# A change to a kernel

A Trainium2 kernel in raw Bass. Each change is traced through the code before it is run; then its result is given, and at the end why.

## The inputs

The reference program's inputs, by name, type and shape:

~~~text
x: float32 [128, 64, 256]
cond_2048: float32 [128, 512]
itok_S_0_1023: int32 [64]
mask_BxS_ik0: int32 [128, 64]
L0_cond_norm_scale: float32 [256]
L0_cond_norm_bias: float32 [256]
L0_cond_Wq: float32 [256, 256]
L0_cond_bq: float32 [256]
L0_cond_Wk: float32 [256, 256]
L0_cond_bk: float32 [256]
L0_cond_Wv: float32 [256, 256]
L0_cond_bv: float32 [256]
L0_cond_film_emb_W: float32 [512, 512]
L0_cond_film_emb_b: float32 [512]
L0_cond_film_norm_scale: float32 [256]
L0_cond_film_norm_bias: float32 [256]
L0_cond_film_out_W: float32 [256, 256]
L0_cond_film_out_b: float32 [256]
L1_cond_W_ada: float32 [512, 768]
L1_cond_b_ada: float32 [768]
L1_cond_gamma: float32 [256]
L1_cond_beta: float32 [256]
L1_cond_W_in: float32 [256, 1024]
L1_cond_conv_w: float32 [512, 1, 4]
L1_cond_conv_b: float32 [512]
L1_cond_W_xp: float32 [512, 96]
L1_cond_W_dt: float32 [64, 512]
L1_cond_b_dt: float32 [512]
L1_cond_A_log: float32 [512, 16]
L1_cond_D_param: float32 [512]
L1_cond_W_out: float32 [512, 256]
~~~

## The kernel

This version passes the check below. Parts that the changes do not touch are left out, as marked.

~~~python
from contextlib import ExitStack
import concourse.bass as bass
from concourse import mybir
ALU = mybir.AluOpType
ACT = mybir.ActivationFunctionType
AX = mybir.AxisListType
F32 = mybir.dt.float32
I32 = mybir.dt.int32
P = 128
BATCH, STEPS, D = 128, 64, 256
COND = 512
HEADS = 16
DH = D // HEADS
FB = D // P
TILES = BATCH * STEPS // P
SEQS = P // STEPS
DI, DS, DTR, TAPS = 512, 16, 64, 4
CB = DI // P
KC = COND // P
T = 4
CHUNKS = STEPS // T
TOK = T * P
ITEMS = DS * T
GROUP = 4
HALF = T // 2
BLOCK = GROUP * HALF
BLOCKS = ITEMS // BLOCK
HTOK = HALF * P
DECAY_BANKS = 4
ON_SCALAR = (1, 3, 5, 16, 26, 36, 45, 47, 49, 51, 53, 55, 57, 59, 61, 63)
RING = 8
LAG = 5
EPS = 1e-5
XRING = 10
AHEAD = 2
MRING = 4
STAGES = 8
FIN = 8
def build(nc, x, cond, itok, mask, norm_scale, norm_bias, Wq, bq, Wk, bk, Wv, bv,
# ... lines 40 to 43 left out
    resid = nc.dram_tensor("resid", (BATCH * STEPS, D), F32, kind="Internal").ap()
    normed = nc.dram_tensor("normed", (BATCH * STEPS, D), F32, kind="Internal").ap()
    ssm_out = nc.dram_tensor("ssm_out", (BATCH, STEPS, D), F32, kind="Internal").ap()
    resid_seq = resid.rearrange("(b t) f -> b t f", t=STEPS)
    normed_seq = normed.rearrange("(b t) f -> b t f", t=STEPS)
    with ExitStack() as ctx:
        def sem(name):
            return ctx.enter_context(nc.semaphore(name))
        def sb(name, shape, stack=ctx, dt=F32):
            return stack.enter_context(nc.sbuf_tensor(name, shape, dt))
        ident = sb("ident", [P, P])
        ones_row = sb("ones_row", [1, P])
        order = sb("order", [1, STEPS], dt=I32)
        w_in = sb("w_in", [P, FB, 2 * DI])
        w_xp = sb("w_xp", [P, CB, DTR + 2 * DS])
        w_dt = sb("w_dt", [P, DI])
        eye_sum = sb("eye_sum", [P, 2 * DS])
        w_out = sb("w_out", [P, CB, D])
        d_diag = sb("d_diag", [P, CB, P])
        decay_rate = sb("decay_rate", [P, CB, DS])
        taps = sb("taps", [P, CB, TAPS])
        col = sb("col", [P, 32])
        conv_bias, dt_bias, d_col = (col[:, 4 * i:4 * i + 4] for i in range(3))
        ns_col, nb_col, bk_col, fns_col, fnb_col = (col[:, 12 + 2 * i:14 + 2 * i] for i in range(5))
        fb_col = col[:, 22:26]
        mod_scale = sb("mod_scale", [P, D])
        mod_shift = sb("mod_shift", [P, D])
        mod_gate = sb("mod_gate", [P, D])
        attn_mem = ExitStack()
        xt = sb("xt", [P, XRING, D], attn_mem)
        w_qv = sb("w_qv", [P, FB, 2 * D], attn_mem)
        w_k = sb("w_k", [P, FB, D], attn_mem)
        w_fo = sb("w_fo", [P, FB, D], attn_mem)
        b_qv = sb("b_qv", [P, 2 * D], attn_mem)
        b_fo = sb("b_fo", [P, D], attn_mem)
        qv = sb("qv", [P, 2 * D], attn_mem)
        b_mod = sb("b_mod", [1, 3 * D], attn_mem)
# ... lines 81 to 128 left out
        xs, dtT, dtx, zs = ([None, None] for _ in range(4))
# ... lines 130 to 147 left out
        bank = [ctx.enter_context(nc.psum_tensor(f"bank{i}", [P, 512], F32)) for i in range(8)]
        b_xT, b_qvp, b_kT, b_kq, b_at, b_y, b_ynT, b_fo_ps = bank
        y_bank = bank[0:HALF]
# ... lines 151 to 162 left out
        s_pe = sem("tensor_setup")
        s_step = sem("vector_setup_steps")
# ... lines 165 to 170 left out
        S = {n: sem(n) for n in names}
# ... lines 172 to 174 left out
        def apart(eng):
            eng.sem_inc(s_apart, 1)
        def later(eng, s, tile, need=1):
            eng.wait_ge(s, tile + need)
        def reuse(eng, s, tile, slots):
            if tile >= slots:
                eng.wait_ge(s, tile + (1 - slots))
        def attention_iterations(eng, iteration):
            for j in range(TILES + STAGES - 1):
                iteration(j, [s for s in range(STAGES) if 0 <= j - s < TILES])
        s_xg = sem("rows_gathered")
        s_side_filled = sem("side_filled")
        s_side_moved = [sem(f"side_moved{i}") for i in range(2)]
# ... lines 188 to 191 left out
        s_tap0 = sem("conv_first_tap")
        s_xs, s_zs = sem("xs_ready"), sem("zs_ready")
        s_softexp, s_dt = sem("softplus_steps"), sem("dt_ready")
        s_dtxT = sem("dt_times_x")
# ... lines 196 to 201 left out
        s_summed = sem("scaled_state_summed")
        s_skip = sem("skip_term_added")
        s_gated = sem("y_gated")
        s_yo = sem("y_rows_ready")
        s_y_out = [sem(f"y_rows_stored{i}") for i in range(2)]
        s_prep = sem("mamba_constants")
        s_prep_a = sem("mamba_constants_scalar")
        s_fin_r = sem("final_resid_loaded")
        s_fin_y = [sem(f"final_y_loaded{i}") for i in range(STEPS // FIN)]
        s_sum = sem("final_sum")
        s_out = sem("out_stored")
        B1, B2, B3 = ITEMS, 2 * ITEMS, 3 * ITEMS
        def at(start, *slots):
            return tuple(start + s for s in slots)
        SLOTS = {"dtr": at(B1, 12, 14), "out1": at(B3, 9, 10, 11), "dt0": at(B1, 17), "z0": at(B1, 18, 19),
                 "bcT": at(B1, 20, 21), "dt1": at(B1, 22), "bc": at(B1, 24, 25), "z1": at(B1, 26, 27),
                 "dt2": at(B1, 28), "z2": at(B1, 30, 31), "dt3": at(B1, 32), "z3": at(B1, 34, 35),
                 "h0": at(0, 37), "h1": at(0, 39), "u0": at(0, 41, 43), "u1": at(0, 45, 47), "u2": at(0, 49, 51),
                 "u3": at(0, 53, 55), "out0": at(B2, 61, 62, 63),
                 "x0": at(B1, 57), "x1": at(B1, 59), "x2": at(B2, 2), "x3": at(B2, 5)}
        POOL_TAPS = [(m, k) for m in range(CB) for k in range(TAPS - 1)]
        POOL_TAP_SLOTS = at(45, *range(2 * len(POOL_TAPS)))
        SILU = B1 + 7
        MOVE_AFTER = {"dtr": 2, "bcT": 2}
        MODULATE, CARRY, LN = at(0, 14, 18), B1 + 9, B1 + 37
        SOFTPLUS = at(B1, *range(39, 39 + 2 * CB))
        ROWS = {"out1": B3 + 12, "out0": B3 + 0}
        BODIES = range(-2, CHUNKS + 1)
        def chunk_at(c, i, position):
            k = c + 2 - position // ITEMS
            return k if position % ITEMS == i and 0 <= k < CHUNKS else None
        SEQUENCE, COMPLETED = {}, {}
        for c in BODIES:
            for i in range(ITEMS):
                for job in SLOTS:
                    first, last = chunk_at(c, i, SLOTS[job][0]), chunk_at(c, i, SLOTS[job][-1])
                    if first is not None:
                        SEQUENCE[job, first] = len(SEQUENCE)
                    if last is not None:
                        COMPLETED[job, last] = len(COMPLETED)
        def side_turn(k, job):
            return SEQUENCE[job, k] % 2, SEQUENCE[job, k] // 2
        def side_of(k, job):
            return side_bank[side_turn(k, job)[0]]
        def filled(eng, k, job):
            eng.wait_ge(s_side_filled, COMPLETED[job, k] + 1)
        def moved(eng, k, job):
            b, turn = side_turn(k, job)
            eng.wait_ge(s_side_moved[b], turn + 1)
        def side_free(eng, k, job):
            b, turn = side_turn(k, job)
            if turn > 0:
                eng.wait_ge(s_side_moved[b], turn)
        def reached(eng, s, value):
            if value > 0:
                eng.wait_ge(s, value)
        def scanned(c):
            return 0 <= c < CHUNKS
        def item_of(i):
            block, k = i // BLOCK, i % BLOCK
            return block % (DS // GROUP) * GROUP + k % GROUP, block // (DS // GROUP) * HALF + k // GROUP
        def index_of(n, t):
            return (t // HALF * (DS // GROUP) + n // GROUP) * BLOCK + t % HALF * GROUP + n % GROUP
        def state_of(n, t):
            return fresh[:, n % GROUP, :] if t % HALF == 0 else state[:, n, :]
        def scalings(on_scalar, i):
            return sum((k in ON_SCALAR) == on_scalar for k in range(i))
        def scaled_item(eng, c, i):
            if i < 0:
                c, i = c - 1, i + ITEMS
            if c < 0:
                return
            on_scalar = i in ON_SCALAR
            eng.wait_ge(s_scaled_a if on_scalar else s_scaled_p,
                        c * scalings(on_scalar, ITEMS) + scalings(on_scalar, i) + 1)
        def scaling(eng, c, i):
            n, t = item_of(i)
            if scalings(i in ON_SCALAR, i) == 0:
                moved(eng, c, "bc")
            eng.wait_ge(s_state, c * ITEMS + i + 1)
            reached(eng, s_summed, c * ITEMS + i + 1 - RING)
            return scaled[:, i % RING, :], state_of(n, t), bc[:, c % 2, t, DS + n:DS + n + 1]
        def attention_over(eng):
            for q in range(2):
                eng.wait_ge(s_x1_out[q], 16 * TILES // 2 + 16)
                eng.wait_ge(s_xh_out[q], 16 * TILES // 2 + 16)
        def mamba_sync(sp):
            attention_over(sp)
            sp.wait_ge(s_step, 5)
            def gather(c):
                for t in range(T):
                    row = sp.value_load(order[0:1, bass.ds(c * T + t, 1)], min_val=0, max_val=STEPS - 1)
                    sp.dma_start(xg[:, t:t + 1, :], normed_seq[:, bass.ds(row, 1), :]).then_inc(s_xg, 16)
            gather(0)
            def store_rows(c, q):
                sp.wait_ge(s_yo, c * 2 + q + 1)
                apart(sp)
                sp.dma_start(ssm_out[:, bass.ds(c * T + 2 * q, 2), :], yo[:, q, :, :]).then_inc(s_y_out[q], 16)
            def prefetch_resid():
                sp.wait_ge(s_state, (CHUNKS - 1) * ITEMS)
                sp.wait_ge(s_summed, (CHUNKS - 1) * ITEMS)
                moved(sp, CHUNKS - 1, "x3")
                for g in range(STEPS // FIN):
                    sp.dma_start(fin_r[:, g * FIN:(g + 1) * FIN, :], resid_seq[:, g * FIN:(g + 1) * FIN, :])\
                        .then_inc(s_fin_r, 16)
# ... lines 307 to 319 left out
        def final_rows(eng, first):
            for q in range(2):
                eng.wait_ge(s_y_out[q], 16 * CHUNKS + 16)
            for g in range(first, STEPS // FIN, 2):
                for t in range(g * FIN, (g + 1) * FIN):
                    row = eng.value_load(order[0:1, t:t + 1], min_val=0, max_val=STEPS - 1)
                    eng.dma_start(fin_y[:, t:t + 1, :], ssm_out[:, bass.ds(row, 1), :]).then_inc(s_fin_y[g], 16)
            for g in range(first, STEPS // FIN, 2):
                eng.wait_ge(s_sum, g + 1)
                eng.dma_start(out[:, g * FIN:(g + 1) * FIN, :], fin_r[:, g * FIN:(g + 1) * FIN, :]).then_inc(s_out, 16)
        def mamba_gpsimd(gp):
            attention_over(gp)
            gp.memset(raw[:, :, 0:(TAPS - 1) * P], 0.0).then_inc(s_carried, 1)
            def modulate(c, step):
                if step == 0:
                    gp.wait_ge(s_xg, (c + 1) * 16 * T)
                    gp.tensor_tensor(xg[:, :, :], xg[:, :, :], mod_scale[:, None, :].to_broadcast([P, T, D]),
                                     ALU.mult).then_inc(s_modulated, 1)
                else:
                    gp.wait_ge(s_modulated, c * 2 + 1)
                    gp.tensor_tensor(xg[:, :, :], xg[:, :, :], mod_shift[:, None, :].to_broadcast([P, T, D]),
                                     ALU.add).then_inc(s_modulated, 1)
            def scale_state(c, i):
                dst, h, cn = scaling(gp, c, i)
                apart(gp)
                gp.tensor_scalar(dst, h, cn, 1.0, ALU.mult, ALU.mult).then_inc(s_scaled_p, 1)
            def add_tap(k, which, step):
                m, j = POOL_TAPS[which]
                done = k * len(POOL_TAPS) + which
                x = xs[k % 2][:, m, :]
                if step == 0:
# ... lines 351 to 354 left out
                    gp.tensor_scalar(tap[:, :], raw[:, m, j * P:j * P + TOK], taps[:, m, j:j + 1], 1.0,
                                     ALU.mult, ALU.mult).then_inc(s_tapmul, 1)
                else:
                    gp.wait_ge(s_tapmul, done + 1)
                    gp.tensor_tensor(x, x, tap[:, :], ALU.add).then_inc(s_tapadd, 1)
            def softplus_times_x(k, m, step):
                v = dtT[k % 2][:, m, :]
                if step == 0:
                    gp.wait_ge(s_softexp, (k + 1) * (CB + 1))
                    gp.tensor_tensor(v, v, tmp[:, m, :], ALU.add).then_inc(s_dt, 1)
                else:
                    gp.wait_ge(s_dt, k * CB + m + 1)
                    gp.tensor_tensor(tmp[:, m, :], v, xs[k % 2][:, m, :], ALU.mult).then_inc(s_dtxT, 1)
            def carry(k):
                gp.wait_ge(s_tapadd, (k + 1) * len(POOL_TAPS))
                apart(gp)
                gp.tensor_copy(raw[:, :, 0:(TAPS - 1) * P], raw[:, :, TOK:TOK + (TAPS - 1) * P])\
                    .then_inc(s_carried, 1)
            def slot(c, i):
                if scanned(c) and i not in ON_SCALAR:
                    scale_state(c, i)
                for step, position in enumerate(POOL_TAP_SLOTS):
                    k = chunk_at(c, i, position)
                    if k is not None:
                        add_tap(k, step // 2, step % 2)
                k = chunk_at(c, i, CARRY)
                if k is not None:
                    carry(k)
                for step, position in enumerate(MODULATE):
                    k = chunk_at(c, i, position)
                    if k is not None:
                        modulate(k, step)
                for step, position in enumerate(SOFTPLUS):
                    k = chunk_at(c, i, position)
                    if k is not None:
                        softplus_times_x(k, step // 2, step % 2)
            for c in BODIES:
                for i in range(ITEMS):
                    slot(c, i)
        def mamba_tensor(pe):
            attention_over(pe)
            pe.wait_ge(s_prep, 1)
            def turn_decay(c, i):
                n, t = item_of(i)
                pe.wait_ge(s_decay, (c * BLOCKS + i // BLOCK) * GROUP * CB + n % GROUP * CB + CB)
                reached(pe, s_state, c * ITEMS + i + 1 - DECAY_BANKS)
                for m in range(CB):
                    mm = pe.transpose(dec_bank[i % DECAY_BANKS][:, m * P:(m + 1) * P],
                                      decay[:, i // BLOCK % 2, n % GROUP, m, t % HALF * P:(t % HALF + 1) * P],
                                      ident[:, :])
                mm.then_inc(s_turned, 1)
            def sum_state(c, i):
                n, t = item_of(i)
                scaled_item(pe, c, i)
                for m in range(CB):
                    mm = pe.matmul(y_bank[t % HALF][:, m * P:(m + 1) * P], scaled[:, i % RING, m * P:(m + 1) * P],
                                   ident[:, :], is_transpose=True, start=False, stop=(n == DS - 1),
                                   skip_group_check=True)
                mm.then_inc(s_summed, 1)
            def skip_term(c, t):
                if t == 0:
                    pe.wait_ge(s_xs, c + 1)
                reached(pe, s_gated, c * T + t - HALF + 1)
                for m in range(CB):
                    mm = pe.matmul(y_bank[t % HALF][:, m * P:(m + 1) * P], d_diag[:, m, :],
                                   xs[c % 2][:, m, t * P:(t + 1) * P],
                                   start=(m == 0), stop=False, skip_group_check=True)
                mm.then_inc(s_skip, 1)
            def fill(k, job, piece):
                pieces = len(SLOTS[job])
                side = side_of(k, job)
                if piece == 0:
                    side_free(pe, k, job)
                kind, b = (job[:-1], int(job[-1])) if job[-1].isdigit() else (job, 0)
                x = xs[k % 2]
                if kind == "out":
                    if piece == 0:
                        pe.wait_ge(s_gated, k * T + 2 * b + 2)
                    both = [(q, m) for q in range(2) for m in range(CB)]
                    for q, m in both[piece * 3:piece * 3 + 3]:
                        t = 2 * b + q
                        mm = pe.matmul(side[:, q * D:(q + 1) * D], zs[k % 2][:, m, t * P:(t + 1) * P], w_out[:, m, :],
                                       start=(m == 0), stop=(m == CB - 1))
                elif kind == "z":
                    mm = pe.matmul(side[:, :], w_in[:, piece, DI + b * P:DI + (b + 1) * P], hT[:, piece, :],
                                   start=(piece == 0), stop=(piece == FB - 1))
                elif kind == "h":
                    pe.wait_ge(s_modulated, (k + 1) * 2)
                    for t in range(T):
                        mm = pe.transpose(side[:, t * P:(t + 1) * P], xg[:, t, b * P:(b + 1) * P], ident[:, :])
                elif kind == "u":
                    if piece == 0:
                        moved(pe, k, "h1")
                    mm = pe.matmul(side[:, :], w_in[:, piece, b * P:(b + 1) * P], hT[:, piece, :],
                                   start=(piece == 0), stop=(piece == FB - 1))
                elif kind == "dtr":
                    pe.wait_ge(s_xs, k + 1)
                    for g in range(P // DTR):
                        m = 2 * piece + g
                        mm = pe.matmul(side[g * DTR:(g + 1) * DTR, :], w_xp[:, m, 0:DTR], x[:, m, :],
                                       start=(piece == 0), stop=(piece == pieces - 1), skip_group_check=True)
                elif kind == "bcT":
                    for g in (2 * piece, 2 * piece + 1):
                        mm = pe.matmul(side[g * 2 * DS:(g + 1) * 2 * DS, :], w_xp[:, g, DTR:DTR + 2 * DS],
                                       x[:, g, :], start=True, stop=True, tile_position=(0, g * 2 * DS))
                elif kind == "bc":
                    if piece == 0:
                        moved(pe, k, "bcT")
                    for t in (2 * piece, 2 * piece + 1):
                        mm = pe.matmul(side[:, t * 2 * DS:(t + 1) * 2 * DS], bcT[:, t * P:(t + 1) * P], eye_sum[:, :],
                                       start=True, stop=True)
                elif kind == "dt":
                    moved(pe, k, "dtr")
                    mm = pe.matmul(side[:, :], w_dt[:, b * P:(b + 1) * P], dtrT[:, :], start=True, stop=True)
                elif kind == "x":
                    pe.wait_ge(s_dtxT, (k + 1) * CB)
                    for m in range(CB):
                        mm = pe.transpose(side[:, m * P:(m + 1) * P], tmp[:, m, b * P:(b + 1) * P], ident[:, :])
                if piece == pieces - 1:
                    mm.then_inc(s_side_filled, 1)
            SKIPS = [index_of(0, t) + LAG - 1 for t in range(T)]
            def slot(c, i):
                if i + 2 < ITEMS:
                    if scanned(c):
                        turn_decay(c, i + 2)
                elif scanned(c + 1):
                    turn_decay(c + 1, i + 2 - ITEMS)
                if scanned(c) and i in SKIPS:
                    skip_term(c, SKIPS.index(i))
                for job in SLOTS:
                    for piece, position in enumerate(SLOTS[job]):
                        k = chunk_at(c, i, position)
                        if k is not None:
                            fill(k, job, piece)
                if i >= LAG and scanned(c):
                    sum_state(c, i - LAG)
                if i < LAG and scanned(c - 1):
                    sum_state(c - 1, i - LAG + ITEMS)
            for c in BODIES:
                for i in range(ITEMS):
                    slot(c, i)
        def mamba_scalar(act):
            attention_over(act)
            act.wait_ge(s_ssm_w, 16 * 7)
            act.activation(decay_rate[:, :, :], decay_rate[:, :, :], ACT.Exp).then_inc(s_prep_a, 1)
            act.wait_ge(s_prep, 1)
            def make_decay(c, block, e):
                half, n, m = block // (DS // GROUP), block % (DS // GROUP) * GROUP + e // CB, e % CB
                reached(act, s_turned, c * ITEMS + (block - 2) * BLOCK + GROUP + e // CB + 1)
                if block == 0 and e < CB:
                    act.wait_ge(s_dt, c * CB + m + 1)
                act.activation(decay[:, block % 2, e // CB, m, :], dtT[c % 2][:, m, half * HTOK:(half + 1) * HTOK],
                               ACT.Exp, scale=decay_rate[:, m, n:n + 1]).then_inc(s_decay, 1)
            def move(k, job):
                filled(act, k, job)
                side = side_of(k, job)
                kind, b = (job[:-1], int(job[-1])) if job[-1].isdigit() else (job, 0)
                if kind == "z":
                    ins = act.activation(zs[k % 2][:, b, :], side[:, :], ACT.Copy)
                elif kind == "h":
                    ins = act.activation(hT[:, b, :], side[:, :], ACT.Copy)
                elif kind == "u":
                    if b == 0:
                        act.wait_ge(s_carried, k + 1)
                    ins = act.activation(raw[:, b, (TAPS - 1) * P:], side[:, :], ACT.Copy)
                elif kind == "dtr":
                    ins = act.activation(dtrT[:, :], side[:, :], ACT.Copy)
                elif kind == "bcT":
                    ins = act.activation(bcT[:, :], side[:, :], ACT.Copy)
                elif kind == "bc":
                    ins = act.activation(bc[:, k % 2, :, :].rearrange("p a b -> p (a b)"),
                                         side[:, 0:T * 2 * DS], ACT.Copy)
                elif kind == "dt":
                    if b == 0:
                        reached(act, s_decay, (k - 1) * BLOCKS * GROUP * CB)
                    act.activation(dtT[k % 2][:, b, :], side[:, :], ACT.Relu, bias=dt_bias[:, b:b + 1])
                    ins = act.activation(tmp[:, b, :], side[:, :], ACT.Abs, bias=dt_bias[:, b:b + 1])
                elif kind == "x":
                    ins = act.activation(dtx[k % 2][:, b, :], side[:, :], ACT.Copy)
                ins.then_inc(s_side_moved[side_turn(k, job)[0]], 1)
                if kind == "u":
                    moved(act, k, job)
                    if b == 0:
                        reached(act, s_skip, (k - 1) * T)
                    act.activation(xs[k % 2][:, b, :], raw[:, b, (TAPS - 1) * P:], ACT.Identity,
                                   scale=taps[:, b, TAPS - 1:TAPS], bias=conv_bias[:, b:b + 1]).then_inc(s_tap0, 1)
                if kind == "dt":
                    moved(act, k, job)
                    act.activation(tmp[:, b, :], tmp[:, b, :], ACT.Exp, scale=-1.0).then_inc(s_softexp, 1)
            def scale_state(c, i):
                dst, h, cn = scaling(act, c, i)
                act.activation(dst, h, ACT.Copy, scale=cn).then_inc(s_scaled_a, 1)
            flat = tmp[:, :, :].rearrange("p a b -> p (a b)")
            def silu_x(k):
                act.wait_ge(s_tapadd, (k + 1) * len(POOL_TAPS))
                x = xs[k % 2][:, :, :].rearrange("p a b -> p (a b)")
                act.activation(x, x, ACT.Silu).then_inc(s_xs, 1)
            def silu_z(k):
                for b in range(CB):
                    moved(act, k, f"z{b}")
                z = zs[k % 2][:, :, :].rearrange("p a b -> p (a b)")
                act.activation(z, z, ACT.Silu).then_inc(s_zs, 1)
            def softplus_log(k):
                act.wait_ge(s_softexp, k * (CB + 1) + CB)
                act.activation(flat, flat, ACT.Ln, bias=1.0).then_inc(s_softexp, 1)
            def slot(c, i):
                for e in (2 * (i % BLOCK), 2 * (i % BLOCK) + 1):
                    if i // BLOCK + 1 < BLOCKS:
                        if scanned(c):
                            make_decay(c, i // BLOCK + 1, e)
                    elif scanned(c + 1):
                        make_decay(c + 1, 0, e)
                if i < 2 and scanned(c - 1) and i - 2 + ITEMS in ON_SCALAR:
                    scale_state(c - 1, i - 2 + ITEMS)
                if i >= 2 and scanned(c) and i - 2 in ON_SCALAR:
                    scale_state(c, i - 2)
                for job in SLOTS:
                    k = chunk_at(c, i, SLOTS[job][-1] + MOVE_AFTER.get(job, 1))
                    if k is not None and job[:3] != "out":
                        move(k, job)
                for start, silu in ((SILU, silu_x), (SILU + B1, silu_z)):
                    k = chunk_at(c, i, start)
                    if k is not None:
                        silu(k)
                k = chunk_at(c, i, LN)
                if k is not None:
                    softplus_log(k)
            for c in BODIES:
                for i in range(ITEMS):
                    slot(c, i)
            final_rows(act, 1)
        def mamba_vector(ve):
            attention_over(ve)
            ve.wait_ge(s_ssm_w, 16 * 7)
            for m in range(CB):
                ve.tensor_scalar(d_diag[:, m, :], ident[:, :], d_col[:, m:m + 1], 1.0, ALU.mult, ALU.mult)\
                    .then_inc(s_step, 1)
            ve.tensor_reduce(eye_sum[:, :], ident[:, :].rearrange("p (g e) -> p e g", e=2 * DS), AX.X, ALU.add)\
                .then_inc(s_step, 1)
            ve.wait_ge(s_prep_a, 1)
            ve.tensor_scalar(decay_rate[:, :, :], decay_rate[:, :, :], -1.0, None, ALU.mult).then_inc(s_step, 1)
            ve.memset(state[:, :, :], 0.0).then_inc(s_step, 1)
            ve.wait_ge(s_step, 19 + 7)
            ve.sem_inc(s_prep, 1)
            def keep_state(c, i):
                n, t = item_of(i)
                h = state[:, n, :] if t % HALF == 0 else fresh[:, n % GROUP, :]
                ve.wait_ge(s_turned, c * ITEMS + i + 1)
                reached(ve, s_state, c * ITEMS + i + 1 - GROUP)
                ve.tensor_tensor(dec_bank[i % DECAY_BANKS][:, :], dec_bank[i % DECAY_BANKS][:, :], h, ALU.mult)\
                    .then_inc(s_kept, 1)
            def feed_state(c, i):
                n, t = item_of(i)
                if n == 0:
                    moved(ve, c, f"x{t}")
                ve.wait_ge(s_kept, c * ITEMS + i + 1)
                scaled_item(ve, c, i - (BLOCK if t % HALF == 0 else ITEMS // 2))
                ve.scalar_tensor_tensor(state_of(n, t), dtx[c % 2][:, t, :], bc[:, c % 2, t, n:n + 1],
                                        dec_bank[i % DECAY_BANKS][:, :], ALU.mult, ALU.add).then_inc(s_state, 1)
            def gate(c, t):
                if t == 0:
                    ve.wait_ge(s_zs, c + 1)
                ve.wait_ge(s_summed, c * ITEMS + index_of(DS - 1, t) + 1)
                z = zs[c % 2][:, :, t * P:(t + 1) * P]
                ve.tensor_tensor(z, y_bank[t % HALF][:, :].rearrange("p (a b) -> p a b", b=P), z, ALU.mult)\
                    .then_inc(s_gated, 1)
            def rows(k, job):
                q = int(job[-1])
                filled(ve, k, job)
                ve.wait_ge(s_y_out[q], k * 16 + 16)
                ve.tensor_tensor(yo[:, q, :, :], side_of(k, job)[:, :].rearrange("p (a b) -> p a b", b=D),
                                 mod_gate[:, None, :].to_broadcast([P, 2, D]), ALU.mult)\
                    .then_inc(s_side_moved[side_turn(k, job)[0]], 1)
                moved(ve, k, job)
                ve.sem_inc(s_yo, 1)
            def two_slots(c, i):
                if scanned(c):
                    keep_state(c, i)
                    keep_state(c, i + 1)
                for t in range(T):
                    if scanned(c - 1) and t >= HALF and i == index_of(0, t) + 2 - ITEMS // 2:
                        gate(c - 1, t)
                    if scanned(c) and t < HALF and i == index_of(0, t) + 2 + ITEMS // 2:
                        gate(c, t)
                if scanned(c):
                    feed_state(c, i)
                    feed_state(c, i + 1)
                for s in (i, i + 1):
                    for job in ROWS:
                        k = chunk_at(c, s, ROWS[job])
                        if k is not None:
                            rows(k, job)
            for c in BODIES:
                for i in range(0, ITEMS, 2):
                    two_slots(c, i)
            ve.wait_ge(s_fin_r, 16 * (STEPS // FIN))
            for g in range(STEPS // FIN):
                rows_g = slice(g * FIN, (g + 1) * FIN)
                ve.wait_ge(s_fin_y[g], 16 * FIN)
                ve.tensor_tensor(fin_r[:, rows_g, :], fin_r[:, rows_g, :], fin_y[:, rows_g, :], ALU.add)\
                    .then_inc(s_sum, 1)
        @block.sync
        def _(sp):
            with nc.allow_non_contiguous_dma(reason="short per-feature vectors"):
                for dst, src in ((ns_col, norm_scale), (nb_col, norm_bias), (bk_col, bk),
                                 (fns_col, film_norm_scale), (fnb_col, film_norm_bias), (fb_col, film_b),
                                 (conv_bias, conv_b), (dt_bias, b_dt), (d_col, D_param)):
                    sp.dma_start(dst, src.rearrange("(c p) -> p c", p=P)).then_inc(s_cols, 16)
            sp.dma_start(cond_s[:, :], cond).then_inc(s_cond, 16)
            sp.dma_start(film_w[:, :, :], film_W.rearrange("(c p) n -> p c n", p=P)).then_inc(s_cond, 16)
            sp.dma_start(ada_w[:, :, :], W_ada.rearrange("(c p) n -> p c n", p=P)).then_inc(s_cond, 16)
            sp.dma_start(b_mod[:, :], b_ada.rearrange("(a n) -> a n", a=1)).then_inc(s_cond, 16)
            sp.dma_start(gamma_bc[:, :], gamma.rearrange("(a n) -> a n", a=1).to_broadcast([P, D])).then_inc(s_cond, 16)
            sp.dma_start(beta_bc[:, :], beta.rearrange("(a n) -> a n", a=1).to_broadcast([P, D])).then_inc(s_cond, 16)
            sp.dma_start(mask_i[:, :], mask_flat.rearrange("(k p) -> k p", p=P)).then_inc(s_cond, 16)
            sp.dma_start(order_i[:, :], itok.rearrange("(a n) -> a n", a=1)).then_inc(s_cond, 16)
# ... lines 671 to 673 left out
            for dst, src in ((b_qv[:, 0:D], bq), (b_qv[:, D:2 * D], bv), (b_fo[:, :], film_out_b)):
                sp.dma_start(dst, src.rearrange("(a n) -> a n", a=1).to_broadcast([P, D])).then_inc(s_attn_w, 16)
            def load(k):
                reuse(sp, S["x1_ready"], k, XRING)
                apart(sp)
                sp.dma_start(xt[:, k % XRING, :], x_tok[k * P:(k + 1) * P, :]).then_inc(s_x[k % XRING], 16)
                reuse(sp, S["mneg_ready"], k, MRING)
                apart(sp)
                sp.dma_start(mask_bc[:, k % MRING, :],
                             mask_flat[k * P:(k + 1) * P].rearrange("(a n) -> a n", a=1).to_broadcast([P, P]))\
                    .then_inc(s_mk[k % MRING], 16)
# ... lines 685 to 708 left out
        def _(gp):
            gp.memset(ident[:, :], 0.0).then_inc(s_pool, 1)
            gp.memset(head_mask[:, :, :], 1.0).then_inc(s_pool, 1)
            gp.memset(half_pow[:, :], -0.5).then_inc(s_pool, 1)
# ... lines 713 to 723 left out
            def normalise(dst, src, norm, slot, done):
                gp.tensor_scalar(dst, src, mv[:, norm, slot, 0:1], rstd[:, norm, slot, 0:1],
                                 ALU.subtract, ALU.mult).then_inc(S[done], 1)
            def iteration(j, stages):
                done = [n for n, stage in enumerate((1, 5, 7)) if stage in stages]
                if done:
# ... lines 730 to 732 left out
                    apart(gp)
                    gp.tensor_scalar(rstd[:, n, p, 1:2], mv[:, n, p, 1:2], EPS, None, ALU.add).then_inc(S["var_plus"], 1)
                    later(gp, S["var_plus"], j - 1)
                    gp.tensor_tensor(rstd[:, n, p, 0:1], rstd[:, n, p, 1:2],
# ... lines 737 to 760 left out
                if 0 in stages:
# ... lines 762 to 764 left out
                    gp.tensor_scalar(mneg[:, j % MRING, :], mask_bc[:, j % MRING, :], 1.0, -1e30,
                                     ALU.is_equal, ALU.mult).then_inc(S["mneg_ready"], 1)
                if 2 in stages:
                    k = j - 2
# ... lines 769 to 774 left out
        def _(pe):
            pe.wait_ge(s_pool, 7)
            pe.wait_ge(s_ve, 1)
            for c in range(KC):
                mm = pe.transpose(bank[0][:, c * P:(c + 1) * P], cond_s[:, c * P:(c + 1) * P], ident[:, :])
            mm.then_inc(s_pe, 1)
            pe.wait_ge(s_ve, 2)
            pe.transpose(bank[1][:, 0:TILES], mask_f[:, :], ident[0:STEPS, 0:STEPS]).then_inc(s_pe, 1)
            pe.wait_ge(s_ae, 2)
            for m in range(4):
                for c in range(KC):
                    mm = pe.matmul(bank[2][:, m * P:(m + 1) * P], film_w[:, c, m * P:(m + 1) * P], cond_T[:, c, :],
                                   start=(c == 0), stop=(c == KC - 1))
            mm.then_inc(s_pe, 1)
            for dst, a, b in ((bank[3], 0, 2 * D), (bank[4], 2 * D, 3 * D)):
                pe.matmul(dst[:, 0:b - a], ones_row[:, :], b_mod[:, a:b], start=True, stop=False)
                for c in range(KC):
                    mm = pe.matmul(dst[:, 0:b - a], cond_T[:, c, :], ada_w[:, c, a:b], start=False,
                                   stop=(c == KC - 1))
            mm.then_inc(s_pe, 1)
            pe.wait_ge(s_attn_w, 16 * 7)
            pe.wait_ge(s_const, 1)
            def heads_product(k, q):
                rows = slice(q * STEPS, (q + 1) * STEPS)
                for h in range(FB):
                    mm = pe.matmul(b_at[:, (q * FB + h) * P:(q * FB + h + 1) * P], vt[rows, k % 4, h * P:(h + 1) * P],
                                   kq[rows, k % 2, h * P:(h + 1) * P], start=True, stop=True)
                return mm
# ... lines 803 to 875 left out
        def _(act):
            act.wait_ge(s_cond, 16 * 8)
            act.activation(cond_t[:, :], cond_s[:, :], ACT.Tanh, scale=0.5).then_inc(s_ae, 1)
            act.wait_ge(s_pe, 1)
            act.activation(cond_T[:, :, :].rearrange("p a b -> p (a b)"), bank[0][:, :], ACT.Copy).then_inc(s_ae, 1)
            def iteration(j, stages):
                if 2 in stages:
# ... lines 883 to 886 left out
                if 3 in stages:
                    k = j - 3
                    later(act, S["kq_turned"], k)
                    reuse(act, S["y_ready"], k, 2)
                    act.activation(kq[:, k % 2, :], b_kq[:, :], ACT.Copy).then_inc(S["kq_ready"], 1)
                if 2 in stages:
                    k = j - 2
# ... lines 894 to 899 left out
                if 1 in stages:
# ... lines 901 to 903 left out
                    for c in range(FB):
                        ins = act.activation(xnT[:, k % 2, c, :], b_xT[:, c * P:(c + 1) * P], ACT.Identity,
                                             scale=ns_col[:, c:c + 1], bias=nb_col[:, c:c + 1])
                    ins.then_inc(S["xnT_ready"], 1)
                if 5 in stages:
                    k = j - 5
                    later(act, S["ynT_ready"], k)
                    reuse(act, S["film_act"], k, 1)
                    for c in range(FB):
                        for q in range(SEQS):
                            a, b = c * P + q * STEPS, k * SEQS + q
                            ins = act.activation(fu[:, a:a + STEPS], b_ynT[:, a:a + STEPS], ACT.Identity,
                                                 scale=film_s[:, c, b:b + 1], bias=film_t[:, c, b:b + 1])
                    ins.then_inc(S["film_in"], 1)
                    later(act, S["film_in"], k)
                    act.activation(fth[:, :], fu[:, :], ACT.Tanh, scale=0.5).then_inc(S["film_tanh"], 1)
# ... lines 920 to 923 left out
        def _(ve):
# ... lines 925 to 928 left out
            ve.scalar_tensor_tensor(cond_t[:, :], cond_t[:, :], 1.0, cond_s[:, :], ALU.add, ALU.mult)\
                .then_inc(s_step, 1)
            ve.wait_ge(s_step, 1)
            ve.tensor_scalar(cond_s[:, :], cond_t[:, :], 0.5, None, ALU.mult).then_inc(s_ve, 1)
            ve.tensor_scalar(mask_f[:, :], mask_i[:, :], 1.0, None, ALU.not_equal).then_inc(s_ve, 1)
            ve.tensor_copy(order_f[:, 0, :], order_i[:, :]).then_inc(s_step, 1)
            ve.wait_ge(s_step, 2)
            ve.tensor_scalar(order_f[:, 1, :], order_f[:, 0, :], 0.0, float(STEPS), ALU.is_lt, ALU.mult)\
                .then_inc(s_step, 1)
            ve.wait_ge(s_step, 3)
            ve.tensor_tensor(order_f[:, 0, :], order_f[:, 0, :], order_f[:, 1, :], ALU.add).then_inc(s_step, 1)
            ve.wait_ge(s_step, 4)
            ve.tensor_scalar(order[:, :], order_f[:, 0, :], 0.0, float(STEPS - 1), ALU.max, ALU.min)\
                .then_inc(s_step, 1)
            ve.wait_ge(s_pe, 2)
            ve.tensor_copy(keep[:, :], bank[1][:, 0:TILES]).then_inc(s_step, 1)
            ve.wait_ge(s_pe, 3)
            ve.wait_ge(s_cols, 16 * 9)
            for c in range(FB):
                ve.tensor_scalar(film_s[:, c, :], bank[2][:, c * P:(c + 1) * P], fb_col[:, c:c + 1], 1.0,
                                 ALU.add, ALU.add).then_inc(s_step, 1)
                ve.tensor_scalar(film_t[:, c, :], bank[2][:, (2 + c) * P:(3 + c) * P], fb_col[:, 2 + c:3 + c], None,
                                 ALU.add).then_inc(s_step, 1)
            ve.wait_ge(s_step, 10)
            for c in range(FB):
                ve.scalar_tensor_tensor(film_t[:, c, :], film_s[:, c, :], fnb_col[:, c:c + 1], film_t[:, c, :],
                                        ALU.mult, ALU.add).then_inc(s_step, 1)
            ve.wait_ge(s_step, 12)
            for c in range(FB):
                ve.tensor_scalar(film_s[:, c, :], film_s[:, c, :], fns_col[:, c:c + 1], None, ALU.mult)\
                    .then_inc(s_step, 1)
            ve.wait_ge(s_pe, 4)
            ve.scalar_tensor_tensor(mod_scale[:, :], bank[3][:, D:2 * D], 1.0, gamma_bc[:, :], ALU.add, ALU.mult)\
                .then_inc(s_step, 1)
            ve.scalar_tensor_tensor(mod_shift[:, :], bank[3][:, D:2 * D], 1.0, beta_bc[:, :], ALU.add, ALU.mult)\
                .then_inc(s_step, 1)
            ve.tensor_copy(mod_gate[:, :], bank[4][:, 0:D]).then_inc(s_step, 1)
            ve.wait_ge(s_step, 17)
            ve.tensor_tensor(mod_shift[:, :], bank[3][:, 0:D], mod_shift[:, :], ALU.add).then_inc(s_step, 1)
            ve.wait_ge(s_attn_w, 16 * 7)
            ve.tensor_scalar(w_fo[:, :, :], w_fo[:, :, :], 0.5, None, ALU.mult).then_inc(s_step, 1)
            ve.wait_ge(s_step, 19)
            ve.wait_ge(s_pool, 7)
            ve.sem_inc(s_const, 1)
            def row_stats(src, norm, k, stats_done, meanvar_done):
                reuse(ve, S[meanvar_done], k, 2)
                ve.bn_stats(stats[:, norm, k % 2, :], src).then_inc(S[stats_done], 1)
            def row_meanvar(norm, k, stats_done, used, meanvar_done):
                later(ve, S[stats_done], k)
                reuse(ve, S[used], k, 2)
                apart(ve)
                ve.bn_aggr(mv[:, norm, k % 2, :], stats[:, norm, k % 2, :]).then_inc(S[meanvar_done], 1)
            def by_head(ap):
                return ap.rearrange("p (h e) -> p h e", e=DH)
            def iteration(j, stages):
# ... lines 984 to 998 left out
                if 2 in stages:
# ... lines 1000 to 1002 left out
                    for c in range(FB):
                        ins = ve.scalar_tensor_tensor(kk[:, c * SEQS:(c + 1) * SEQS, :].rearrange("p a b -> p (a b)"),
                                                      b_kT[:, c * P:(c + 1) * P], bk_col[:, c:c + 1],
                                                      mneg[:, k2 % MRING, :], ALU.add, ALU.add)
                    ins.then_inc(S["k_biased"], 1)
                if 0 in stages:
                    ve.wait_ge(s_x[j % XRING], 16 * (j // XRING) + 16)
# ... lines 1010 to 1021 left out
                if 6 in stages:
                    later(ve, S["film_tanh"], k6)
                    reuse(ve, S["proj_ready"], k6, 1)
                    ve.scalar_tensor_tensor(fs[:, :, :].rearrange("p a b -> p (a b)"), fth[:, :], 1.0, fu[:, :],
                                            ALU.add, ALU.mult).then_inc(S["film_act"], 1)
                if 2 in stages:
                    later(ve, S["qv_ready"], k2)
# ... lines 1029 to 1065 left out
_INS = ['x', 'cond_2048', 'itok_S_0_1023', 'mask_BxS_ik0', 'L0_cond_norm_scale', 'L0_cond_norm_bias',
# ... lines 1067 to 1071 left out
_OUTS = [((BATCH, STEPS, D), 'float32')]
def kernel(**inputs):
# ... lines 1074 to 1079 left out
    for name in _INS:
        a = _np.ascontiguousarray(inputs[name])
        arrays[f"in_{name}_dram"] = a
        args.append(nc.dram_tensor(f"in_{name}_dram", a.shape, _mybir.dt.from_np(a.dtype), kind="ExternalInput").ap())
    for i, (shape, dtype) in enumerate(_OUTS):
        dt = _mybir.dt.from_np(_np.dtype(dtype))
        args.append(nc.dram_tensor(f"out_{i}_dram", shape, dt, kind="ExternalOutput").ap())
# ... lines 1087 to 1091 left out
~~~

## The check

Each version is built for the chip and then run in the instruction-level simulator with its race detector on. The run must end, and the outputs must be finite and agree with the reference within bounds. A version can fail by a data race, a semaphore race, a deadlock, NaN or inf, wrong values, a read of memory that it has not written, or a refusal by the build. The simulator fills memory that was never written with NaN and refuses most reads of bytes that still belong to an earlier tile.

## Change 1, to the kernel above

~~~diff
--- before.py
+++ after.py
@@ -59,7 +59,6 @@
         w_dt = sb("w_dt", [P, DI])
         eye_sum = sb("eye_sum", [P, 2 * DS])
         w_out = sb("w_out", [P, CB, D])
-        d_diag = sb("d_diag", [P, CB, P])
         decay_rate = sb("decay_rate", [P, CB, DS])
         taps = sb("taps", [P, CB, TAPS])
         col = sb("col", [P, 32])
@@ -223,6 +222,7 @@
         POOL_TAP_SLOTS = at(45, *range(2 * len(POOL_TAPS)))
         SILU = B1 + 7
         MOVE_AFTER = {"dtr": 2, "bcT": 2}
+        X_COPY = tuple(SLOTS[f"x{t}"][0] - 1 for t in range(T))
         MODULATE, CARRY, LN = at(0, 14, 18), B1 + 9, B1 + 37
         SOFTPLUS = at(B1, *range(39, 39 + 2 * CB))
         ROWS = {"out1": B3 + 12, "out0": B3 + 0}
@@ -394,6 +394,8 @@
         def mamba_tensor(pe):
             attention_over(pe)
             pe.wait_ge(s_prep, 1)
+            for y in y_bank:
+                pe.matmul(y[:, :], ident[:, :], w_in[:, 0, 0:512], start=True, stop=True).then_inc(s_pe, 1)
             def turn_decay(c, i):
                 n, t = item_of(i)
                 pe.wait_ge(s_decay, (c * BLOCKS + i // BLOCK) * GROUP * CB + n % GROUP * CB + CB)
@@ -405,21 +407,14 @@
                 mm.then_inc(s_turned, 1)
             def sum_state(c, i):
                 n, t = item_of(i)
+                if n == 0:
+                    pe.wait_ge(s_skip, c * T + t + 1)
                 scaled_item(pe, c, i)
                 for m in range(CB):
                     mm = pe.matmul(y_bank[t % HALF][:, m * P:(m + 1) * P], scaled[:, i % RING, m * P:(m + 1) * P],
                                    ident[:, :], is_transpose=True, start=False, stop=(n == DS - 1),
                                    skip_group_check=True)
                 mm.then_inc(s_summed, 1)
-            def skip_term(c, t):
-                if t == 0:
-                    pe.wait_ge(s_xs, c + 1)
-                reached(pe, s_gated, c * T + t - HALF + 1)
-                for m in range(CB):
-                    mm = pe.matmul(y_bank[t % HALF][:, m * P:(m + 1) * P], d_diag[:, m, :],
-                                   xs[c % 2][:, m, t * P:(t + 1) * P],
-                                   start=(m == 0), stop=False, skip_group_check=True)
-                mm.then_inc(s_skip, 1)
             def fill(k, job, piece):
                 pieces = len(SLOTS[job])
                 side = side_of(k, job)
@@ -472,15 +467,12 @@
                         mm = pe.transpose(side[:, m * P:(m + 1) * P], tmp[:, m, b * P:(b + 1) * P], ident[:, :])
                 if piece == pieces - 1:
                     mm.then_inc(s_side_filled, 1)
-            SKIPS = [index_of(0, t) + LAG - 1 for t in range(T)]
             def slot(c, i):
                 if i + 2 < ITEMS:
                     if scanned(c):
                         turn_decay(c, i + 2)
                 elif scanned(c + 1):
                     turn_decay(c + 1, i + 2 - ITEMS)
-                if scanned(c) and i in SKIPS:
-                    skip_term(c, SKIPS.index(i))
                 for job in SLOTS:
                     for piece, position in enumerate(SLOTS[job]):
                         k = chunk_at(c, i, position)
@@ -529,8 +521,6 @@
                         reached(act, s_decay, (k - 1) * BLOCKS * GROUP * CB)
                     act.activation(dtT[k % 2][:, b, :], side[:, :], ACT.Relu, bias=dt_bias[:, b:b + 1])
                     ins = act.activation(tmp[:, b, :], side[:, :], ACT.Abs, bias=dt_bias[:, b:b + 1])
-                elif kind == "x":
-                    ins = act.activation(dtx[k % 2][:, b, :], side[:, :], ACT.Copy)
                 ins.then_inc(s_side_moved[side_turn(k, job)[0]], 1)
                 if kind == "u":
                     moved(act, k, job)
@@ -570,7 +560,7 @@
                     scale_state(c, i - 2)
                 for job in SLOTS:
                     k = chunk_at(c, i, SLOTS[job][-1] + MOVE_AFTER.get(job, 1))
-                    if k is not None and job[:3] != "out":
+                    if k is not None and job[:3] != "out" and job[0] != "x":
                         move(k, job)
                 for start, silu in ((SILU, silu_x), (SILU + B1, silu_z)):
                     k = chunk_at(c, i, start)
@@ -586,15 +576,12 @@
         def mamba_vector(ve):
             attention_over(ve)
             ve.wait_ge(s_ssm_w, 16 * 7)
-            for m in range(CB):
-                ve.tensor_scalar(d_diag[:, m, :], ident[:, :], d_col[:, m:m + 1], 1.0, ALU.mult, ALU.mult)\
-                    .then_inc(s_step, 1)
             ve.tensor_reduce(eye_sum[:, :], ident[:, :].rearrange("p (g e) -> p e g", e=2 * DS), AX.X, ALU.add)\
                 .then_inc(s_step, 1)
             ve.wait_ge(s_prep_a, 1)
             ve.tensor_scalar(decay_rate[:, :, :], decay_rate[:, :, :], -1.0, None, ALU.mult).then_inc(s_step, 1)
             ve.memset(state[:, :, :], 0.0).then_inc(s_step, 1)
-            ve.wait_ge(s_step, 19 + 7)
+            ve.wait_ge(s_step, 19 + 3)
             ve.sem_inc(s_prep, 1)
             def keep_state(c, i):
                 n, t = item_of(i)
@@ -618,6 +605,15 @@
                 z = zs[c % 2][:, :, t * P:(t + 1) * P]
                 ve.tensor_tensor(z, y_bank[t % HALF][:, :].rearrange("p (a b) -> p a b", b=P), z, ALU.mult)\
                     .then_inc(s_gated, 1)
+            def seed(c, t):
+                if t == 0:
+                    ve.wait_ge(s_xs, c + 1)
+                if c == 0:
+                    ve.wait_ge(s_pe, 4 + HALF)
+                reached(ve, s_gated, c * T + t - HALF + 1)
+                ve.tensor_tensor(y_bank[t % HALF][:, :].rearrange("p (a b) -> p a b", b=P),
+                                 xs[c % 2][:, :, t * P:(t + 1) * P], d_col[:, :, None].to_broadcast([P, CB, P]),
+                                 ALU.mult).then_inc(s_skip, 1)
             def rows(k, job):
                 q = int(job[-1])
                 filled(ve, k, job)
@@ -627,6 +623,10 @@
                     .then_inc(s_side_moved[side_turn(k, job)[0]], 1)
                 moved(ve, k, job)
                 ve.sem_inc(s_yo, 1)
+            def copy_x(k, t):
+                filled(ve, k, f"x{t}")
+                ve.tensor_copy(dtx[k % 2][:, t, :], side_of(k, f"x{t}")[:, :])\
+                    .then_inc(s_side_moved[side_turn(k, f"x{t}")[0]], 1)
             def two_slots(c, i):
                 if scanned(c):
                     keep_state(c, i)
@@ -636,10 +636,17 @@
                         gate(c - 1, t)
                     if scanned(c) and t < HALF and i == index_of(0, t) + 2 + ITEMS // 2:
                         gate(c, t)
+                for t in range(T):
+                    if scanned(c) and i == index_of(0, t) + 2:
+                        seed(c, t)
                 if scanned(c):
                     feed_state(c, i)
                     feed_state(c, i + 1)
                 for s in (i, i + 1):
+                    for t in range(T):
+                        k = chunk_at(c, s, X_COPY[t])
+                        if k is not None:
+                            copy_x(k, t)
                     for job in ROWS:
                         k = chunk_at(c, s, ROWS[job])
                         if k is not None:
~~~

### Trace

**Step 1. The diff, hunk by hunk.**
- The SBUF tensor `d_diag` [P, 4, 128] goes.
- `X_COPY` is added: x0 (B1+57) gives 120, x1 gives 122, x2 (B2+2) gives 129, x3 (B2+5) gives 132.
- Tensor: two matmuls `ident` × `w_in[:, 0, 0:512]` into `y_bank` 0 and 1, each incrementing `s_pe`.
- Tensor: `sum_state` waits on `s_skip` at n == 0. `skip_term` and `SKIPS` go, and with them the waits of `skip_term` on `s_xs` and `s_gated`.
- Scalar: `move` no longer handles x jobs.
- Vector: four `d_diag` builds go, and the wait becomes `19 + 3`.
- Vector: `seed` (writes y_bank, increments `s_skip`) and `copy_x` (side bank to `dtx`, increments `s_side_moved`) are added.

**Step 2. `d_diag` and the `s_step` count.** Both users of `d_diag` are removed. The old tail was 4 + 1 + 1 + 1 = 7. Now `eye_sum`, `decay_rate` and `state` give 3, so 22 is reached exactly. `sp.wait_ge(s_step, 5)` concerns setup values and is unchanged.

**Step 3. The priming matmuls.** Operands: `ident` [128,128] and 512 fp32 columns of `w_in`, output one 2 KiB bank. Is `w_in` loaded by then? Vector waits `s_ssm_w` at 16 * 7 before `s_prep`, and PE waits `s_prep`. The load list is left out. The old "u" and "z" fills reach `w_in` with no further wait on a weight load on PE, so the same cover serves. Are banks 0 and 1 free of attention reads? `attention_over(pe)` and `s_prep` both precede. Vector and Scalar pass their own attention work before contributing to `s_prep`.

`s_pe` in printed setup receives 1 (cond), 1 (mask), 1 (film), and 1 after the bank 3/4 loop: 4. The priming pair makes 6. `ve.wait_ge(s_pe, 4 + HALF)` is 6, met only once both have completed. The earlier waits (1 to 4) are on values raised by the same engine in order.

**Step 4. Written bits.** `sum_state` uses `start=False`, `is_transpose=True` on fp32. Will it add onto a Vector write? The Trainium skill's PSUM page says that Vector writes neither set nor clear the bits, and that a matmul without the first flag accumulates onto engine-written data where the bit is set. Priming with `start=True` over 512 columns and 128 partitions sets all bits of both banks. The printed mamba code issues no further `start=True` into `y_bank`; `skip_term` was the only one. `dec_bank` and `side_bank` are declared in left-out lines; four plus two plus the two y banks make eight. `stop` has no effect on bits by the same page. The transpose is 4-byte, so the never-accumulates warning for 1- and 2-byte elements does not apply.

**Step 5. Seed values and operands.** Old result: `d_diag[:, m, :].T @ xs[:, m, tokens]` = d[p, m] * xs[p, m, token]. The seed computes the same with `d_col[:, :, None]` broadcast over 128 tokens. Shapes [P, 4, 128] match; the output is fp32 in PSUM, and both inputs are in SBUF from partition 0. `d_col` was loaded under `s_cols` at 16 * 9, waited on by Vector in setup.

**Step 6. Seed ordering on the y banks.** `index_of(0, t)` is 0, 4, 32, 36, so seeds fall at Vector slots 2, 6, 34, 38.
- seed(c, 0) needs `s_gated` 4c-1; gate(c-1, 2) runs at slot 2 just above it.
- seed(c, 1) needs 4c; gate(c-1, 3) is at slot 6.
- seed(c, 2) needs 4c+1; gate(c, 0) is at 34.
- seed(c, 3) needs 4c+2; gate(c, 1) is at 38.

Each gate waits `s_summed` for n = 15 of that bank: items 59, 63, 27, 31, summed at PE slots 0, 4 (of body c), 32, 36. Thus no PE write to that bank is in flight. The next PE writes there are sums of items 0, 4, 32, 36 at PE slots 5, 9, 37, 41, each held by `s_skip` at c*T+t+1. First trip: c=0, t=0 waits `s_skip` ≥ 1 and the seed waits `s_pe` ≥ 6. Last: c=15, t=3 waits 64, and 16*4 seeds give 64. No bank conflict follows.

**Step 7. Does the seed loop lock up?** seed(c, 0) at Vector slot 2 follows keep_state(2), (3), turned at PE slots 0 and 1, and needs `s_xs` c+1, made at ACT body c-1 slot 7. PE reaches its `s_skip` wait only at slot 5. For item 4 at PE slot 9, Vector at slot 6 needs items 6 and 7 turned, at PE slots 4 and 5. The chain moves.

**Step 8. `xs` reuse.** ACT overwrites `xs[k % 2]` after `reached(act, s_skip, (k - 1) * T)`. That count now means the seeds of chunk k-2 have read it. Is gpsimd's read in `softplus_times_x` still ordered, now that ACT no longer waits for x fills? seed(k-2, 3) follows copy_x(k-2, 3), whose `filled` follows PE's wait on `s_dtxT`. It is ordered through Vector.

**Step 9. `tmp` reuse.** ACT formerly learned from x3's move that PE had read `tmp`. Now `dt0` of chunk k writes `tmp` at body k-1 slot 18 after `filled(act, k, "dt0")`. x3 of chunk k-1 is filled at slot 5 of that body, earlier on the same cumulative `s_side_filled`. PE matmuls complete in program order per the Trainium skill's TensorE page, so that wait covers it.

**Step 10. `copy_x` one slot before its fill: deadlock?**
- x0: Vector pair 56, after feeding 56 and 57, waits for PE slot 57. PE there needs turn_decay(59): `s_state` c*64+56, met; `s_dtxT` comes from gpsimd slots 39 to 46; side_free needs u2, moved at ACT slot 52.
- x1: Vector pair 58 waits for PE slot 59. turn_decay(61) needs c*64+58, met by feed 57 (fed in the prior pair); u3 is moved at ACT slot 56.
- x2: position 129 is body k, s = 1, after feeds 0 and 1. PE slot 2 turns item 4, needing c*64+1; its bank was x1's, copied.
- x3: s = 4, after feeds 4 and 5. PE slot 5 turns item 7, needing c*64+4; its bank was out0's, released by `rows` at slot 0.

In body -1, chunk 0's x0 and x1 need no state. out0 at slot 61 needs x0's bank, already copied. All progress.

**Step 11. `dtx` and `s_side_moved`.** feed_state waits `moved` for x{t} at items 0, 4, 32, 36; the copies come earlier in Vector's stream. Old `dtx` readers of chunk k-2 are Vector instructions whose `s_state` completions PE and Vector have since waited on. ACT and Vector both increment `s_side_moved[b]`, but each next fill of a bank waits `side_free` for the previous turn, so increments are serial. Vector reading PSUM with one input is legal.

**Step 12. Hidden lines.** `add_tap`, `mamba_sync` and others are partly left out. `prefetch_resid` still waits for x3's move, which implies PE's last `tmp` read and the bank's earlier turns.

**Step 13. Weighing.** No fault was found. The riskiest new access is the transpose accumulation onto the Vector-written seed. It is closed by the priming `start=True` matmuls for the bits and by `pe.wait_ge(s_skip, c * T + t + 1)` for the order. The early `copy_x` waits are the second risk and progress at every trip. The forecast is a pass.

Verdict before the run: it passes the check (chance of passing: 86 in 100).

### Result

The version passed the check.

## Why change 1 passed

A near version deadlocked:

~~~text
DeadlockException: Deadlock detected!
simulate(): machine quiescent with 23 timeline(s) still parked — deadlock:
  Core 0: DVE waits for an instruction of its own.
  Core 0: DVE is stuck at I-36576 (TensorTensor, kernel.py:614): y_gated (Sem198) 
~~~

From that version to this one:

~~~diff
--- before.py
+++ after.py
@@ -637,4 +637,5 @@
                     if scanned(c) and t < HALF and i == index_of(0, t) + 2 + ITEMS // 2:
                         gate(c, t)
+                for t in range(T):
                     if scanned(c) and i == index_of(0, t) + 2:
                         seed(c, t)
~~~

The tightest place is the hand-over of a y bank on the Vector queue. `seed(c, 0)` overwrites the bank that `gate(c - 1, 2)` must still read, and it waits through `reached(ve, s_gated, c * T + t - HALF + 1)`, which is 4c-1. The increment that brings `s_gated` to 4c-1 is `gate(c - 1, 2)` itself, on the same queue.

Both fall at i = 2: `index_of(0, 0) + 2` is 2, and `index_of(0, 2) + 2 - ITEMS // 2` is 32 + 2 - 32. In the passing version the second `for t in range(T):` starts only after all gates of the pair are issued, so the increment stands ahead of the wait.

The near version lacks that line, so one loop holds both calls. At t = 0 it issues the seed, and the gate comes only at t = 2. For c = 0 the value is -1 and nothing waits. For c = 1 the seed needs 3, while only gates (0, 0) and (0, 1) have been issued, so the count stays at 2. The message agrees: "DVE waits for an instruction of its own", on `y_gated`, at a TensorTensor, likely this seed. The deciding rule comes from the code and the message: an engine cannot pass a wait whose increment it issues later.

The accumulation itself holds because the priming `start=True` matmuls set the written bits, as the Trainium skill's PSUM page describes.

The trace in hindsight. The forecast was right. Step 6 decided it: it placed each gate against its seed, with "gate(c-1, 2) runs at slot 2 just above it", which is exactly the order that the near version breaks. Recounted, its needs 4c-1, 4c, 4c+1 and 4c+2, sum slots 0, 4, 32 and 36, and total of 64 seeds stand. Step 3 rested on left-out lines for the loading of `w_in`, and step 4's count of eight banks rested on unprinted declarations of the decay and side banks. The pass settles both in the simulator, along with the early `copy_x` waits of step 10. It also settles the accumulation onto Vector-written data there; no chip run is shown.

To carry over. When a change puts a wait on an engine whose own later instruction raises that semaphore, unroll the issuing loop for a trip where both calls fall in the same slot. Check that the increment is issued first, beyond the first trip, where the wait value may be zero or less.
